# A change to a kernel

A Trainium2 kernel in Tile for eight cores. Each change is traced through the code before it is run; then its result is given, and at the end why.

## The inputs

From the reference program:

~~~python
kernel_name = 'mk_recurrent_d1_jaxref_r8_9edaf7'
_drawn_inputs = setup_float32
def setup_float32(seed: int=0):
    np.random.seed(seed)
    _w = jnp.asarray
    def _L0_attn_setup():
        import jax, jax.numpy as jnp
        import numpy as np
        import math
        B, S, D = (1, 256, 512)
        H, KV, HD = (32, 8, 128)
        GROUPS = H // KV
        SYS_LEN, IMG_LEN = (35, 72)
        ENH, SUP = (1.5, 0.5)
        ROPE_BASE = 10000.0
        def _rope_cos_sin(seq_len, dtype):
            inv_freq = 1.0 / ROPE_BASE ** (jnp.arange(0, HD, 2, dtype=jnp.float32) / HD)
            pos = jnp.arange(seq_len, dtype=jnp.float32)
            freqs = pos[:, None] * inv_freq[None, :]
            emb = jnp.concatenate([freqs, freqs], axis=-1)
            return (jnp.cos(emb).astype(dtype), jnp.sin(emb).astype(dtype))
        def _rotate_half(x):
            x1, x2 = (x[..., :HD // 2], x[..., HD // 2:])
            return jnp.concatenate([-x2, x1], axis=-1)
        key = jax.random.key(0)
        ks = jax.random.split(key, 5)
        scale = 0.02
        return {'hidden_states': jax.random.normal(ks[0], (B, S, D), dtype=jnp.float32), 'wq': jax.random.normal(ks[1], (H * HD, D), dtype=jnp.float32) * scale, 'wk': jax.random.normal(ks[2], (KV * HD, D), dtype=jnp.float32) * scale, 'wv': jax.random.normal(ks[3], (KV * HD, D), dtype=jnp.float32) * scale, 'wo': jax.random.normal(ks[4], (D, H * HD), dtype=jnp.float32) * scale}
    _L0_attn_in = _L0_attn_setup()
    def _L0_ffn_setup():
        import jax, jax.numpy as jnp
        import numpy as np
        LORA_SCALE = 16.0 / jnp.sqrt(16.0)
        TOP_K = 2
        key = jax.random.key(0)
        k1, k2, k3, k4 = jax.random.split(key, 4)
        B_, S, D, O, E, R = (4, 256, 512, 512, 4, 16)
        x = jax.random.normal(k1, (B_, S, D), dtype=jnp.float32)
        router_w = jax.random.normal(k2, (E, D), dtype=jnp.float32) * 0.02
        A = jax.random.normal(k3, (E, R, D), dtype=jnp.float32) * 0.02
        B = jax.random.normal(k4, (O,), dtype=jnp.float32)
        B = jax.random.normal(k4, (E, O, R), dtype=jnp.float32) * 0.02
        return {'x': x, 'router_w': router_w, 'A': A, 'B': B}
    _L0_ffn_in = _L0_ffn_setup()
    _d = {'L0_attn_hidden_states': _L0_attn_in['hidden_states'], 'L0_attn_wq': _L0_attn_in['wq'], 'L0_attn_wk': _L0_attn_in['wk'], 'L0_attn_wv': _L0_attn_in['wv'], 'L0_attn_wo': _L0_attn_in['wo'], 'L0_ffn_router_w': _L0_ffn_in['router_w'], 'L0_ffn_A': _L0_ffn_in['A'], 'L0_ffn_B': _L0_ffn_in['B']}
    _x0 = _d['L0_attn_hidden_states']
    _d['L0_attn_hidden_states'] = jax.random.normal(jax.random.fold_in(jax.random.key(0), 1), (8, 256, 512), dtype=_x0.dtype)
    del _x0
    return _d
def setup_float32(seed=0):
    import zlib
    import numpy as np
    out = dict(_drawn_inputs(seed))
    spreads = {}
    factors = {'L0_attn_wq': 8.0,
     'L0_attn_wk': 8.0,
     'L0_attn_wv': 8.0,
     'L0_attn_wo': 8.0,
     'L0_ffn_router_w': 8.0,
     'L0_ffn_A': 8.0,
     'L0_ffn_B': 8.0}
    for name, (base, spread) in spreads.items():
        noise = np.random.default_rng([zlib.crc32(name.encode()), seed]).standard_normal(out[name].shape)
        drawn = base * np.exp(spread * noise) if base else spread * noise
        out[name] = jnp.asarray(drawn.astype(out[name].dtype))
    for name, factor in factors.items():
        out[name] = (out[name] * factor).astype(out[name].dtype)
    return out
def setup_inputs():
    return {k: jnp.asarray(v).astype(jnp.bfloat16) for k, v in setup_float32(0).items()}
~~~

## The kernel

This version passes the check below.

~~~python
import numpy as np
from concourse import mybir
import concourse.bass as bass
from concourse import dve_ops
from concourse.libnrt import PhysicalAddress, get_dma_mask_from_physical, logical_to_physical_core_id
F32 = mybir.dt.float32
BF = mybir.dt.bfloat16
HF = mybir.dt.float16
ALU = mybir.AluOpType
ACT = mybir.ActivationFunctionType
AX = mybir.AxisListType
NG = 8
P = 128
ROWS = 107
NARM = 256
def input_shard_spec():
    return {"L0_attn_hidden_states": (("core_a", "core_b", "hbm"), None, None)}
def _tables():
    inv = 1.0 / 10000.0 ** (np.arange(0, 128, 2, dtype=np.float64) / 128)
    fr = np.arange(256, dtype=np.float64)[:, None] * inv[None]
    cos = np.concatenate([np.cos(fr), np.cos(fr)], -1).T
    sin = np.concatenate([np.sin(fr), -np.sin(fr)], -1).T
    ks = np.where(np.arange(256) < 35, 0.5, np.where(np.arange(256) < ROWS, 1.5, 1.0))
    ksb = np.broadcast_to(ks[None], (128, 256))
    a = np.concatenate([cos, sin, ksb], 1).astype(np.float16)
    q = np.arange(128)[:, None]
    k = np.arange(128)[None]
    tri = np.where(q >= k, 0.0, -1e30)
    mask = np.concatenate([np.zeros((128, 128)), tri], 1)
    sm = np.where(q >= ROWS, ks[None, :128], 1.0)
    e = np.arange(4)
    lo = np.broadcast_to((e[None, :] < e[:, None]).astype(np.float64).reshape(1, 16), (128, 16))
    b = np.concatenate([mask, sm, lo], 1).astype(np.float32)
    return np.ascontiguousarray(a), np.ascontiguousarray(b)
def kernel(tc, ins, outs):
    nc = tc.nc
    x = ins["L0_attn_hidden_states"]
    wq, wk, wv, wo = (ins["L0_attn_" + n] for n in ("wq", "wk", "wv", "wo"))
    rw, fA, fB = ins["L0_ffn_router_w"], ins["L0_ffn_A"], ins["L0_ffn_B"]
    out = outs[0]
    ta, tb = _tables()
    tabA = nc.inline_tensor(ta, name="tab_a")
    tabB = nc.inline_tensor(tb, name="tab_b")
    with tc.sbuf_pool(name="w", bufs=1) as wp, tc.sbuf_pool(name="act", bufs=2) as ap, \
            tc.psum_pool(name="acc", bufs=1) as pacc, tc.psum_pool(name="pp", bufs=2) as pp:
        GR = [(1, 2), (2, 4), (4, 6), (6, 8)]
        NB = [6, 10, 10, 10]
        R = [wp.tile([P, 8, n * 128], BF, name=f"R{p}") for p, n in enumerate(NB)]
        fin = wp.tile([P, 2, 8, 512], BF, name="fin")
        fz = fin[:].rearrange("p t r d -> p (t r d)")
        nc.gpsimd.memset(fz[:, 0:4096], 0.0)
        nc.vector.memset(fz[:, 4096:8192], 0.0)
        with tc.collective(replica_groups=[list(range(8))], shared_outs=[r[:] for r in R] + [fin[:, 0], fin[:, 1]], sems=6) as cc:
            xs = wp.tile([P, 2, 512], BF, name="xs")
            nc.sync.dma_start(out=xs[:], in_=x[0].rearrange("(j p) d -> p j d", p=P))
            pid = nc.sync.partition_id()
            wqg = wq.rearrange("(g r) d -> r g d", g=8)
            wog = wo.rearrange("r (g c) -> r g c", g=8)
            shq = wp.tile([P, 7, 256], BF, name="shq")
            sho = wp.tile([P, 7, 256], BF, name="sho")
            shk = wp.tile([P, 4, 128], BF, name="shk")
            shv = wp.tile([P, 4, 128], BF, name="shv")
            wk0 = wp.tile([P, 512], BF, name="wk0")
            wv0 = wp.tile([P, 512], BF, name="wv0")
            wq0 = wp.tile([P, 4, 512], BF, name="wq0")
            wo0 = wp.tile([P, 4, 512], BF, name="wo0")
            tA = wp.tile([P, 768], HF, name="tA")
            tB = wp.tile([P, 400], F32, name="tB")
            def share(eng, pid, lo, hi):
                hi_, lo_ = pid // 2, pid % 2
                eng.dma_start(out=shq[:, lo - 1:hi - 1], in_=wqg[bass.ds(hi_ * 128, 128), lo:hi, bass.ds(lo_ * 256, 256)])
                eng.dma_start(out=sho[:, lo - 1:hi - 1], in_=wog[bass.ds(hi_ * 128, 128), lo:hi, bass.ds(lo_ * 256, 256)])
                ck = (pid % 4) * 128
                for w_, s_ in ((wk, shk), (wv, shv)):
                    if lo == 1:
                        eng.dma_start(out=s_[:, 0], in_=w_[128:256, bass.ds(ck, 128)])
                    else:
                        w2 = w_[256:1024].rearrange("(q b r) d -> r b q d", b=2, r=128)
                        eng.dma_start(out=s_[:, 1:4], in_=w2[:, bass.ds(pid // 4, 1), :, bass.ds(ck, 128)].rearrange("r b q d -> r (b q) d"))
            nc.scalar.dma_start(out=wk0[:], in_=wk[0:128])
            nc.scalar.dma_start(out=wv0[:], in_=wv[0:128])
            wq0v = wq[0:512].rearrange("(h r) d -> r h d", h=4)
            nc.scalar.dma_start(out=wq0[:, 0:2], in_=wq0v[:, 0:2])
            nc.scalar.dma_start(out=wq0[:, 2:4], in_=wq0v[:, 2:4])
            nc.scalar.dma_start(out=tA[:], in_=tabA[:])
            share(nc.sync, pid, 1, 2)
            share(nc.sync, pid, 2, 8)
            nc.sync.dma_start(out=wo0[:], in_=wo[:, 0:512].rearrange("(o r) c -> r o c", o=4))
            nc.sync.dma_start(out=tB[:], in_=tabB[:])
            ar = wp.tile([68, 512], BF, name="ar")
            nc.sync.dma_start(out=ar[0:64], in_=fA.rearrange("e r d -> (e r) d"))
            nc.sync.dma_start(out=ar[64:68], in_=rw[:])
            bl = wp.tile([P, 16, 16], BF, name="bl")
            nc.sync.dma_start(out=bl[:], in_=fB.rearrange("e (o p) r -> p (e o) r", p=P))
            bn = wp.tile([P, 4, 4, 16], BF, name="bn")
            cosb = tA[:, 0:256].unsqueeze(1)
            sinb = tA[:, 256:512].unsqueeze(1)
            ksb = tA[:, 512:768]
            mask = tB[:, 0:256]
            smat = tB[:, 256:384]
            lowm = tB[:, 384:400]
            ident = wp.tile([P, P], BF, name="ident")
            nc.gpsimd.memset(ident[:], 0.0)
            nc.gpsimd.affine_select(out=ident[:], in_=ident[:], pattern=[[-1, P]], compare_op=ALU.not_equal, fill=1.0, base=0, channel_multiplier=1)
            identh = wp.tile([P, P], HF, name="identh")
            nc.vector.tensor_copy(identh[:], ident[:])
            mhalf = wp.tile([P, 2], F32, name="mhalf")
            nc.vector.memset(mhalf[:], -0.5)
            warm = wp.tile([P, 1], F32, name="warm")
            nc.scalar.activation(warm[:], mhalf[:, 0:1], ACT.Exp)
            st = wp.tile([P, 2, 6], F32, name="st")
            mv = wp.tile([P, 2, 2], F32, name="mv")
            rstd = wp.tile([P, 2], F32, name="rstd")
            xn = wp.tile([P, 2, 512], HF, name="xn")
            xT = wp.tile([P, 4, 256], HF, name="xT")
            def ln():
                for j in range(2):
                    nc.vector.bn_stats(st[:, j], xs[:, j])
                    nc.vector.bn_aggr(mv[:, j], st[:, j])
                nc.vector.tensor_scalar(out=rstd[:], in0=mv[:, :, 1], scalar1=1e-5, scalar2=None, op0=ALU.add)
                nc.gpsimd.tensor_tensor(rstd[:], rstd[:], mhalf[:], op=ALU.pow)
            def ln2():
                for j in range(2):
                    nc.vector.tensor_scalar(out=xn[:, j], in0=xs[:, j], scalar1=mv[:, j, 0:1], scalar2=rstd[:, j:j + 1], op0=ALU.subtract, op1=ALU.mult)
            def ln_t():
                xps = pp.tile([P, 4, 256], HF, tag="sc", name="xps")
                for j in range(2):
                    for i in range(4):
                        nc.tensor.transpose(xps[:, i, j * 128:(j + 1) * 128], xn[:, j, i * 128:(i + 1) * 128], identh[:])
                nc.vector.tensor_copy(xT[:], xps[:])
            def evac(eng, dst, src):
                if eng == "v":
                    nc.vector.tensor_copy(dst, src)
                else:
                    nc.scalar.copy(dst, src)
            def prep(p, lo_b, hi_b, tag, eng):
                lo, hi = GR[p]
                blocks = []
                for w_ in (shq, sho):
                    for g in range(lo, hi):
                        blocks += [w_[:, g - 1, 0:128], w_[:, g - 1, 128:256]]
                blocks += [shk[:, p], shv[:, p]]
                ps = pp.tile([P, (hi_b - lo_b) * 128], BF, tag=tag, name="wps")
                for i in range(lo_b, hi_b):
                    nc.tensor.transpose(ps[:, (i - lo_b) * 128:(i - lo_b + 1) * 128], blocks[i], ident[:])
                evac(eng, srcs[p][:, lo_b * 128:hi_b * 128], ps[:])
            def send(p):
                inc = cc.remote_dma_broadcast_einops(R[p][:], srcs[p][:], remote_sem=cc.sems[p], repeat="R p f -> S p R f")
                cc.wait_inc(cc.sems[p], inc, acquire=[R[p][:]])
            srcs = [wp.tile([P, n * 128], BF, name=f"src{p}") for p, n in enumerate(NB)]
            wkv0T = wp.tile([P, 8, 128], BF, name="wkv0T")
            wq0T = wp.tile([P, 4, 4, 128], BF, name="wq0T")
            wo0T = wp.tile([P, 4, 512], BF, name="wo0T")
            def own_kv(tag, eng):
                ps = pp.tile([P, 1024], BF, tag=tag, name="wps")
                for i in range(4):
                    nc.tensor.transpose(ps[:, i * 128:(i + 1) * 128], wk0[:, i * 128:(i + 1) * 128], ident[:])
                for i in range(4):
                    nc.tensor.transpose(ps[:, 512 + i * 128:512 + (i + 1) * 128], wv0[:, i * 128:(i + 1) * 128], ident[:])
                evac(eng, wkv0T[:].rearrange("p a b -> p (a b)"), ps[:])
            def own_q(hp, tag, eng):
                ps = pp.tile([P, 2, 4, 128], BF, tag=tag, name="wps")
                for hh in range(2):
                    for i in range(4):
                        nc.tensor.transpose(ps[:, hh, i], wq0[:, 2 * hp + hh, i * 128:(i + 1) * 128], ident[:])
                evac(eng, wq0T[:, 2 * hp:2 * hp + 2], ps[:])
            def own_o(hp, tag, eng):
                ps = pp.tile([P, 2, 512], BF, tag=tag, name="wps")
                for hh in range(2):
                    h = 2 * hp + hh
                    for o in range(4):
                        nc.tensor.transpose(ps[:, hh, o * 128:(o + 1) * 128], wo0[:, o, h * 128:(h + 1) * 128], ident[:])
                evac(eng, wo0T[:, 2 * hp:2 * hp + 2], ps[:])
            def loc(g):
                for p, (lo, hi) in enumerate(GR):
                    if lo <= g < hi:
                        return R[p], g - lo, hi - lo
            def wq_l(g, h, ki):
                if g == 0:
                    return wq0T[:, h, ki]
                r, gi, ng = loc(g)
                o = (2 * gi + ki % 2) * 128
                return r[:, 2 * h + ki // 2, o:o + 128]
            def wkv_l(g, ki, v):
                if g == 0:
                    return wkv0T[:, 4 * v + ki]
                r, gi, ng = loc(g)
                o = (4 * ng + v) * 128
                return r[:, 4 * gi + ki, o:o + 128]
            def wo_r(g, h):
                if g == 0:
                    return wo0T[:, h]
                r, gi, ng = loc(g)
                o = (2 * ng + 2 * gi + h % 2) * 128
                return r[:, bass.DynSlice(h // 2, 4, step=2), o:o + 128]
            s = [pacc.tile([P, 512], F32, name=f"s{t}") for t in range(2)]
            T = [dict() for _ in range(NG)]
            isq = -1.0 / np.sqrt(128.0)
            def proj_kv(g):
                d = T[g]
                raw = d["raw"] = ap.tile([P, 5, 256], HF, tag="raw", name="raw", bufs=2)
                v16 = d["v"] = ap.tile([P, 2, 128], HF, tag="v16", name="v16", bufs=4)
                kv = pp.tile([P, 512], F32, tag="pj", name="kv")
                for i in range(4):
                    nc.tensor.matmul(kv[:, 0:256], wkv_l(g, i, 0), xT[:, i], start=(i == 0), stop=(i == 3))
                for j in range(2):
                    for i in range(4):
                        nc.tensor.matmul(kv[:, 256 + j * 128:384 + j * 128], xT[:, i, j * 128:(j + 1) * 128], wkv_l(g, i, 1), start=(i == 0), stop=(i == 3))
                d["kv"] = kv
            def ev_kv(g):
                d = T[g]
                nc.scalar.copy(d["raw"][:, 0], d["kv"][:, 0:256])
                nc.scalar.copy(d["v"][:].rearrange("p a b -> p (a b)"), d["kv"][:, 256:512])
            def proj_q(g, hp):
                qp = T[g]["qp%d" % hp] = pp.tile([P, 2, 256], F32, tag="pj", name="qp")
                for hh in range(2):
                    for i in range(4):
                        nc.tensor.matmul(qp[:, hh], wq_l(g, 2 * hp + hh, i), xT[:, i], start=(i == 0), stop=(i == 3))
            def ev_q(g, hp):
                nc.scalar.copy(T[g]["raw"][:, 2 * hp + 1:2 * hp + 3], T[g]["qp%d" % hp][:])
            def rope_part(g, a, b, eng):
                d = T[g]
                raw = d["raw"]
                n = b - a
                if a == 0:
                    d["qk"] = ap.tile([P, 5, 256], HF, tag="qk", name="qk", bufs=3)
                    d["kp"] = ap.tile([P, 256], HF, tag="kp", name="kp", bufs=3)
                qk = d["qk"]
                t1 = ap.tile([P, n, 256], HF, tag="t1%d" % (n == 3), name="t1")
                t2 = ap.tile([P, n, 256], HF, tag="t2%d" % (n == 3), name="t2")
                nc.vector.tensor_tensor(t1[:], raw[:, a:b], cosb.to_broadcast([P, n, 256]), op=ALU.mult)
                nc.vector.tensor_tensor(t2[0:64], raw[64:128, a:b], sinb[64:128].to_broadcast([64, n, 256]), op=ALU.mult)
                nc.vector.tensor_tensor(t2[64:128], raw[0:64, a:b], sinb[0:64].to_broadcast([64, n, 256]), op=ALU.mult)
                eng.tensor_tensor(qk[:, a:b], t1[:], t2[:], op=ALU.add)
                if a == 0:
                    eng.tensor_tensor(d["kp"][:], qk[:, 0], ksb, op=ALU.mult)
            def rope(g, hp):
                rope_part(g, 0, 3, nc.gpsimd) if hp == 0 else rope_part(g, 3, 5, nc.gpsimd)
            def score0(g, tag="sc"):
                d = T[g]
                qk = d["qk"]
                d["mx"] = [ap.tile([P, 1], F32, tag=f"mx{i}", name=f"mx{i}", bufs=3) for i in range(8)]
                d["sums"] = ap.tile([P, 8], F32, tag="sums", name="sums", bufs=3)
                d["rinv"] = ap.tile([P, 8], F32, tag="rinv", name="rinv", bufs=3)
                d["pr"] = ap.tile([P, 4, 384], HF, tag="pr", name="pr", bufs=2)
                d["pn"] = ap.tile([P, 4, 384], HF, tag="pn", name="pn", bufs=2)
                d["sm"] = ap.tile([P, 4, 384], F32, tag="sm", name="sm", bufs=2)
                s0 = d["s0"] = pp.tile([P, 4, 128], F32, tag=tag, name="s0")
                for h in range(4):
                    nc.tensor.matmul(s0[:, h], qk[:, 1 + h, 0:128], qk[:, 0, 0:128], start=True, stop=True)
            def max0(g):
                d = T[g]
                s0 = d["s0"]
                nc.vector.tensor_tensor(s0[96:128, :, 0:ROWS], s0[96:128, :, 0:ROWS], smat[96:128, 0:ROWS].unsqueeze(1).to_broadcast([32, 4, ROWS]), op=ALU.mult)
                for h in range(4):
                    nc.vector.custom_op(dve_ops.TENSOR_TENSOR_REDUCE_ADD_MIN, out=d["sm"][:, h, 0:128], in0=s0[:, h], in1=mask[:, 128:256], s0=3e38, s1=isq, accum_out=d["mx"][h][:])
            def exp0(g, lo=0, hi=4):
                d = T[g]
                for h in range(lo, hi):
                    nc.scalar.activation(d["pr"][:, h, 0:128], d["sm"][:, h, 0:128], ACT.Exp, bias=d["mx"][h][:], scale=-1.0, accum_out=d["sums"][:, h:h + 1])
            def norm0(g, dve=False):
                d = T[g]
                nc.vector.reciprocal(d["rinv"][:, 0:4], d["sums"][:, 0:4])
                if dve:
                    for h in range(4):
                        nc.vector.tensor_scalar(out=d["pn"][:, h, 0:128], in0=d["pr"][:, h, 0:128], scalar1=d["rinv"][:, h:h + 1], scalar2=None, op0=ALU.mult)
                else:
                    nc.gpsimd.tensor_tensor(d["pn"][:, :, 0:128], d["pr"][:, :, 0:128], d["rinv"][:, 0:4].unsqueeze(2).to_broadcast([P, 4, 128]), op=ALU.mult)
            def score1(g, hp, tag="sc"):
                d = T[g]
                qk, kp = d["qk"], d["kp"]
                s1 = d["s1%d" % hp] = pp.tile([P, 2, 256], F32, tag=tag, name="s1")
                for hh in range(2):
                    nc.tensor.matmul(s1[:, hh], qk[:, 1 + 2 * hp + hh, 128:256], kp[:], start=True, stop=True)
            def max1(g, hp):
                d = T[g]
                s1 = d["s1%d" % hp]
                for hh in range(2):
                    h = 2 * hp + hh
                    nc.vector.custom_op(dve_ops.TENSOR_TENSOR_REDUCE_ADD_MIN, out=d["sm"][:, h, 128:384], in0=s1[:, hh], in1=mask, s0=3e38, s1=isq, accum_out=d["mx"][4 + h][:])
            def exp1(g, hp):
                d = T[g]
                for hh in range(2):
                    h = 2 * hp + hh
                    nc.scalar.activation(d["pr"][:, h, 128:384], d["sm"][:, h, 128:384], ACT.Exp, bias=d["mx"][4 + h][:], scale=-1.0, accum_out=d["sums"][:, 4 + h:5 + h])
            def norm1(g, hp, dve=False):
                d = T[g]
                a, b = 2 * hp, 2 * hp + 2
                nc.vector.reciprocal(d["rinv"][:, 4 + a:4 + b], d["sums"][:, 4 + a:4 + b])
                if dve:
                    for h in range(a, b):
                        nc.vector.tensor_scalar(out=d["pn"][:, h, 128:384], in0=d["pr"][:, h, 128:384], scalar1=d["rinv"][:, 4 + h:5 + h], scalar2=None, op0=ALU.mult)
                else:
                    nc.gpsimd.tensor_tensor(d["pn"][:, a:b, 128:384], d["pr"][:, a:b, 128:384], d["rinv"][:, 4 + a:4 + b].unsqueeze(2).to_broadcast([P, 2, 256]), op=ALU.mult)
            def pt_t(g, t, eng="v"):
                d = T[g]
                n = t + 1
                pt = d["pt"] = pp.tile([P, n, 4, 128], HF, tag="po", name="pt")
                for kt in range(n):
                    for h in range(4):
                        o = 0 if t == 0 else 128 + kt * 128
                        nc.tensor.transpose(pt[:, kt, h], d["pn"][:, h, o:o + 128], identh[:])
                pts = d["pts"] = ap.tile([P, n, 4, 128], HF, tag="pts" if t == 0 else "ptt", name="ptt", bufs=2 - t)
                evac(eng, pts[:], pt[:])
            def av_t(g, t):
                d = T[g]
                if "ob" not in d:
                    d["ob"] = ap.tile([P, 4, 256], HF, tag="ob", name="ob")
                ot = pp.tile([P, 4, 128], F32, tag="pj", name="ot")
                for kt in range(t + 1):
                    nc.tensor.matmul(ot[:], d["v"][:, kt], d["pts"][:, kt], start=(kt == 0), stop=(kt == t))
                nc.scalar.copy(d["ob"][:, :, t * 128:(t + 1) * 128], ot[:])
            def pt_(g, hp):
                d = T[g]
                pn = d["pn"]
                pt = d["pt"] = pp.tile([P, 2 * 384], HF, tag="po", name="pt")
                ptk0 = pt[:, 0:512].rearrange("p (h q) -> p h q", h=2)
                ptk1 = pt[:, 512:768].rearrange("p (h q) -> p h q", h=2)
                for hh in range(2):
                    h = 2 * hp + hh
                    nc.tensor.transpose(ptk0[:, hh, 0:128], pn[:, h, 0:128], identh[:])
                    nc.tensor.transpose(ptk0[:, hh, 128:256], pn[:, h, 128:256], identh[:])
                    nc.tensor.transpose(ptk1[:, hh], pn[:, h, 256:384], identh[:])
            def ev_pt(g, hp, eng="v"):
                d = T[g]
                pts = d["pts%d" % hp] = ap.tile([P, 2 * 384], HF, tag="pts", name="pts")
                evac(eng, pts[:], d["pt"][:])
            def av(g, hp):
                d = T[g]
                if hp == 0:
                    d["ob"] = ap.tile([P, 4, 256], HF, tag="ob", name="ob")
                pts, v16 = d["pts%d" % hp], d["v"]
                ot = d["ot"] = pp.tile([P, 2, 256], F32, tag="po", name="ot")
                nc.tensor.matmul(ot[:], v16[:, 0], pts[:, 0:512].rearrange("p (h q) -> p h q", h=2), start=True, stop=False)
                nc.tensor.matmul(ot[:, :, 128:256], v16[:, 1], pts[:, 512:768].rearrange("p (h q) -> p h q", h=2), start=False, stop=True)
            def ev_o(g, hp):
                nc.scalar.copy(T[g]["ob"][:, 2 * hp:2 * hp + 2], T[g]["ot"][:])
            def wout(g, hp, ts=(0, 1)):
                for h in (2 * hp, 2 * hp + 1):
                    for t in ts:
                        nc.tensor.matmul(s[t][:], T[g]["ob"][:, h, t * 128:(t + 1) * 128], wo_r(g, h), start=(g == 0 and h == 0), stop=(g == NG - 1 and h == 3))
            gsil = wp.tile([P, 2, 512], F32, name="gsil")
            arT = wp.tile([P, 4, 68], HF, name="arT")
            bT = wp.tile([64, 512], HF, name="bT")
            mid = wp.tile([P, 2, 68], F32, name="mid")
            ga = wp.tile([P, 2, 4, 4], F32, name="ga")
            gb = wp.tile([P, 2, 4, 4], F32, name="gb")
            rank = wp.tile([P, 2, 4], F32, name="rank")
            m1 = wp.tile([P, 2], F32, name="m1")
            ex = wp.tile([P, 2, 4], F32, name="ex")
            sm = wp.tile([P, 2], F32, name="sm")
            mg = wp.tile([P, 2, 64], HF, name="mg")
            mgT = wp.tile([64, 256], HF, name="mgT")
            def ffn_w():
                aps = pp.tile([P, 4, 68], BF, tag="pj", name="aps")
                for i in range(4):
                    nc.tensor.transpose(aps[:, i], ar[:, i * 128:(i + 1) * 128], ident[0:68, 0:68])
                nc.scalar.copy(arT[:], aps[:])
                bps = pp.tile([64, 512], BF, tag="sc", name="bps")
                for o in range(4):
                    nc.tensor.transpose(bps[:, o * 128:(o + 1) * 128], bn[:, o].rearrange("p e r -> p (e r)"), ident[:])
                nc.scalar.copy(bT[:], bps[:])
            def ffn_mid():
                mps = pp.tile([P, 2, 68], F32, tag="pj", name="mps")
                for t in range(2):
                    for i in range(4):
                        nc.tensor.matmul(mps[:, t], xT[:, i, t * 128:(t + 1) * 128], arT[:, i], start=(i == 0), stop=(i == 3))
                nc.scalar.copy(mid[:], mps[:])
            lg = mid[:, :, 64:68]
            tt = nc.vector.tensor_tensor
            gate = []
            for t in range(2):
                oth = mid[:, t, 64:68].unsqueeze(1).to_broadcast([P, 4, 4])
                me = mid[:, t, 64:68].unsqueeze(2).to_broadcast([P, 4, 4])
                gate.append(lambda t=t, oth=oth, me=me: tt(ga[:, t], oth, me, op=ALU.is_gt))
                gate.append(lambda t=t, oth=oth, me=me: tt(gb[:, t], oth, me, op=ALU.is_equal))
            gate.append(lambda: nc.vector.tensor_reduce(out=m1[:], in_=lg, axis=AX.X, op=ALU.max))
            gate.append(lambda: tt(gb[:], gb[:], lowm.rearrange("p (a b) -> p a b", a=4).unsqueeze(1).to_broadcast([P, 2, 4, 4]), op=ALU.mult))
            gate.append(lambda: tt(ex[:], lg, m1[:].unsqueeze(2).to_broadcast([P, 2, 4]), op=ALU.subtract))
            gate.append(lambda: tt(ga[:], ga[:], gb[:], op=ALU.add))
            gate.append(lambda: nc.scalar.activation(ex[:], ex[:], ACT.Exp))
            gate.append(lambda: nc.vector.tensor_reduce(out=rank[:], in_=ga[:], axis=AX.X, op=ALU.add))
            gate.append(lambda: nc.vector.scalar_tensor_tensor(ex[:], rank[:], 1.5, ex[:], op0=ALU.is_lt, op1=ALU.mult))
            gate.append(lambda: nc.vector.tensor_reduce(out=sm[:], in_=ex[:], axis=AX.X, op=ALU.add))
            gate.append(lambda: nc.vector.reciprocal(sm[:], sm[:]))
            gate.append(lambda: nc.vector.scalar_tensor_tensor(ex[:], ex[:], 2.0, sm[:].unsqueeze(2).to_broadcast([P, 2, 4]), op0=ALU.mult, op1=ALU.mult))
            for t in range(2):
                gate.append(lambda t=t: tt(mg[:, t].rearrange("p (e r) -> p e r", e=4), mid[:, t, 0:64].rearrange("p (e r) -> p e r", e=4), ex[:, t].unsqueeze(2).to_broadcast([P, 4, 16]), op=ALU.mult))
            def fill(n=1):
                for _ in range(n):
                    if gate:
                        gate.pop(0)()
            def ffn_g():
                gps = pp.tile([64, 256], HF, tag="pj", name="gps")
                for t in range(2):
                    nc.tensor.transpose(gps[:, t * 128:(t + 1) * 128], mg[:, t], identh[:])
                nc.scalar.copy(mgT[:], gps[:])
            def ffn_d(t):
                dp = pp.tile([P, 512], F32, tag="pj", name="dp")
                nc.tensor.matmul(dp[:], mgT[:, t * 128:(t + 1) * 128], bT[:], start=True, stop=True)
                nc.scalar.activation(gsil[:, t], dp[:], ACT.Tanh)
                nc.vector.scalar_tensor_tensor(gsil[:, t], gsil[:, t], 1.0, dp[:], op0=ALU.add, op1=ALU.mult)
            res = wp.tile([P, 2, 512], BF, name="res")
            def finish(t):
                nc.vector.tensor_tensor(gsil[:, t], s[t][:], gsil[:, t], op=ALU.mult)
                nc.vector.tensor_tensor(res[:, t], gsil[:, t], xs[:, t], op=ALU.add)
            def gather():
                for arm in tc.SwitchCoreId([mybir.EngineType.Pool], n=NARM):
                    rank = arm.logical % 8
                    chip = arm.logical - rank
                    me = arm.pa.phys
                    to = [logical_to_physical_core_id(chip + r, arm.node_id_4, trn_type="TRN2") for r in range(8)]
                    dst = PhysicalAddress.from_phys(to[0])
                    mask = get_dma_mask_from_physical(me, to[0])
                    total = sum(bin(get_dma_mask_from_physical(f, to[0])).count("1") for f in to)
                    for t in range(2):
                        cc.remote_dma(fin[:, t, rank], res[:, t], remote_sem=cc.sems[4 + t], pid=dst.pnc, routing_id=dst.rid, dma_engine_mask=mask)
                    if rank == 0:
                        for t in range(2):
                            cc.wait_inc(cc.sems[4 + t], total, acquire=[fin[:, t]])
            E = mybir.EngineType
            with tc.manual_schedule(engines={E.PE, E.Activation, E.DVE, E.Pool}):
                ln()
                own_kv("pj", "s")
                own_q(0, "sc", "s")
                ln2()
                ln_t()
                own_q(1, "pj", "s")
                prep(0, 0, 6, "po", "v")
                send(0)
                proj_kv(0)
                ev_kv(0)
                rope_part(0, 0, 1, nc.vector)
                proj_q(0, 0)
                ev_q(0, 0)
                rope_part(0, 1, 3, nc.vector)
                proj_q(0, 1)
                ev_q(0, 1)
                rope_part(0, 3, 5, nc.vector)
                prep(1, 0, 5, "po", "s")
                prep(1, 5, 10, "po", "s")
                send(1)
                own_o(0, "pj", "s")
                prep(2, 0, 5, "sc", "s")
                score0(0)
                max0(0)
                exp0(0)
                score1(0, 0)
                max1(0, 0)
                exp1(0, 0)
                prep(2, 5, 10, "po", "v")
                send(2)
                norm0(0)
                own_o(1, "po", "v")
                score1(0, 1)
                norm1(0, 0)
                max1(0, 1)
                exp1(0, 1)
                prep(3, 0, 5, "po", "v")
                prep(3, 5, 10, "po", "v")
                norm1(0, 1)
                nc.gpsimd.tensor_copy(bn[:], bl[:].rearrange("p (e o) r -> p o e r", e=4))
                send(3)
                proj_kv(1)
                ev_kv(1)
                pt_(0, 0)
                ev_pt(0, 0)
                proj_q(1, 0)
                ev_q(1, 0)
                pt_(0, 1)
                ev_pt(0, 1)
                rope(1, 0)
                proj_q(1, 1)
                ev_q(1, 1)
                av(0, 0)
                ev_o(0, 0)
                rope(1, 1)
                av(0, 1)
                ev_o(0, 1)
                wout(0, 0)
                ffn_w()
                wout(0, 1)
                ffn_mid()
                fill(4)
                score0(1)
                max0(1)
                exp0(1)
                score1(1, 0)
                max1(1, 0)
                proj_kv(2)
                ev_kv(2)
                exp1(1, 0)
                norm0(1)
                proj_q(2, 0)
                ev_q(2, 0)
                score1(1, 1)
                max1(1, 1)
                norm1(1, 0)
                exp1(1, 1)
                rope(2, 0)
                fill(1)
                proj_q(2, 1)
                ev_q(2, 1)
                rope_part(2, 3, 5, nc.vector)
                norm1(1, 1)
                fill(2)
                proj_kv(3)
                ev_kv(3)
                proj_q(3, 0)
                ev_q(3, 0)
                fill(2)
                rope(3, 0)
                proj_q(3, 1)
                ev_q(3, 1)
                for g in range(2, 6):
                    j = g + 2
                    score0(g)
                    max0(g)
                    score1(g, 0)
                    pt_(g - 1, 0)
                    ev_pt(g - 1, 0)
                    max1(g, 0)
                    exp0(g, 0, 2)
                    proj_kv(j)
                    ev_kv(j)
                    exp0(g, 2, 4)
                    proj_q(j, 0)
                    av(g - 1, 0)
                    ev_o(g - 1, 0)
                    exp1(g, 0)
                    ev_q(j, 0)
                    score1(g, 1)
                    rope(g + 1, 1)
                    norm0(g)
                    fill(2)
                    pt_(g - 1, 1)
                    ev_pt(g - 1, 1)
                    max1(g, 1)
                    wout(g - 1, 0)
                    norm1(g, 0)
                    fill(1)
                    av(g - 1, 1)
                    ev_o(g - 1, 1)
                    exp1(g, 1)
                    if g == 5:
                        norm1(g, 1)
                    rope(j, 0)
                    proj_q(j, 1)
                    ev_q(j, 1)
                    if g < 5:
                        norm1(g, 1)
                    wout(g - 1, 1)
                    if g == 3:
                        fill(99)
                        ffn_g()
                        ffn_d(0)
                    if g == 4:
                        ffn_d(1)
                score0(6)
                max0(6)
                score1(6, 0)
                pt_(5, 0)
                ev_pt(5, 0, "s")
                exp0(6)
                max1(6, 0)
                score1(6, 1, "pj")
                rope_part(7, 3, 5, nc.vector)
                av(5, 0)
                ev_o(5, 0)
                exp1(6, 0)
                norm0(6)
                pt_(5, 1)
                ev_pt(5, 1)
                max1(6, 1)
                score0(7)
                max0(7)
                av(5, 1)
                ev_o(5, 1)
                wout(5, 0)
                score1(7, 0, "pj")
                score1(7, 1)
                exp1(6, 1)
                norm1(6, 0)
                pt_t(6, 0)
                wout(5, 1)
                exp0(7)
                max1(7, 0)
                av_t(6, 0)
                norm1(6, 1)
                exp1(7, 0)
                max1(7, 1)
                norm0(7, True)
                wout(6, 0, (0,))
                wout(6, 1, (0,))
                pt_t(7, 0)
                pt_t(6, 1)
                exp1(7, 1)
                av_t(7, 0)
                av_t(6, 1)
                norm1(7, 0)
                norm1(7, 1, True)
                wout(7, 0, (0,))
                wout(7, 1, (0,))
                finish(0)
                pt_t(7, 1)
                wout(6, 0, (1,))
                wout(6, 1, (1,))
                av_t(7, 1)
                wout(7, 0, (1,))
                wout(7, 1, (1,))
                finish(1)
                gather()
        oo = out.rearrange("b (t p) d -> t p b d", p=P)
        for t in range(2):
            nc.sync.dma_start(out=oo[t], in_=fin[:, t])
~~~

## The check

Each version is built for the chip and then run in the instruction-level simulator with its race detector on. The run must end, and the outputs must be finite and agree with the reference within bounds. A version can fail by a data race, a semaphore race, a deadlock, NaN or inf, wrong values, a read of memory that it has not written, or a refusal by the build. The simulator fills memory that was never written with NaN and refuses most reads of bytes that still belong to an earlier tile. Tile gives a tile its slot at its first write; tiles of one tag take their slots in the order in which the code first writes them, while other ready work may be reordered; a deadlock over slots is found when the kernel is built.

## Change 1, to the kernel above

~~~diff
--- before.py
+++ after.py
@@ -47,61 +47,71 @@
         NB = [6, 10, 10, 10]
         R = [wp.tile([P, 8, n * 128], BF, name=f"R{p}") for p, n in enumerate(NB)]
         fin = wp.tile([P, 2, 8, 512], BF, name="fin")
+        ident = wp.tile([P, P], BF, name="ident")
+        nc.gpsimd.memset(ident[:], 0.0)
+        nc.gpsimd.affine_select(out=ident[:], in_=ident[:], pattern=[[-1, P]], compare_op=ALU.not_equal, fill=1.0, base=0, channel_multiplier=1)
         fz = fin[:].rearrange("p t r d -> p (t r d)")
         nc.gpsimd.memset(fz[:, 0:4096], 0.0)
         nc.vector.memset(fz[:, 4096:8192], 0.0)
         with tc.collective(replica_groups=[list(range(8))], shared_outs=[r[:] for r in R] + [fin[:, 0], fin[:, 1]], sems=6) as cc:
+            ep_cm = tc.sbuf_pool(name="early", bufs=1)
+            ep = ep_cm.__enter__()
             xs = wp.tile([P, 2, 512], BF, name="xs")
             nc.sync.dma_start(out=xs[:], in_=x[0].rearrange("(j p) d -> p j d", p=P))
             pid = nc.sync.partition_id()
             wqg = wq.rearrange("(g r) d -> r g d", g=8)
             wog = wo.rearrange("r (g c) -> r g c", g=8)
-            shq = wp.tile([P, 7, 256], BF, name="shq")
-            sho = wp.tile([P, 7, 256], BF, name="sho")
-            shk = wp.tile([P, 4, 128], BF, name="shk")
-            shv = wp.tile([P, 4, 128], BF, name="shv")
-            wk0 = wp.tile([P, 512], BF, name="wk0")
-            wv0 = wp.tile([P, 512], BF, name="wv0")
-            wq0 = wp.tile([P, 4, 512], BF, name="wq0")
-            wo0 = wp.tile([P, 4, 512], BF, name="wo0")
+            shq = ep.tile([P, 7, 256], BF, name="shq")
+            sho = ep.tile([P, 7, 256], BF, name="sho")
+            shk = ep.tile([P, 4, 128], BF, name="shk")
+            shv = ep.tile([P, 4, 128], BF, name="shv")
+            wk0 = ep.tile([P, 512], BF, name="wk0")
+            wv0 = ep.tile([P, 512], BF, name="wv0")
+            wq0 = ep.tile([P, 4, 512], BF, name="wq0")
+            wo0 = ep.tile([P, 4, 512], BF, name="wo0")
             tA = wp.tile([P, 768], HF, name="tA")
             tB = wp.tile([P, 400], F32, name="tB")
-            def share(eng, pid, lo, hi):
-                hi_, lo_ = pid // 2, pid % 2
-                eng.dma_start(out=shq[:, lo - 1:hi - 1], in_=wqg[bass.ds(hi_ * 128, 128), lo:hi, bass.ds(lo_ * 256, 256)])
-                eng.dma_start(out=sho[:, lo - 1:hi - 1], in_=wog[bass.ds(hi_ * 128, 128), lo:hi, bass.ds(lo_ * 256, 256)])
-                ck = (pid % 4) * 128
+            hi_, lo_, qd_, pr_ = pid // 2, pid % 2, pid % 4, pid // 4
+            sq, so, sk, sp2 = hi_ * 128, lo_ * 256, qd_ * 128, pr_ * 128
+            def share(p):
+                lo, hi = GR[p]
+                nc.sync.dma_start(out=shq[:, lo - 1:hi - 1], in_=wqg[bass.ds(sq, 128), lo:hi, bass.ds(so, 256)])
+                nc.sync.dma_start(out=sho[:, lo - 1:hi - 1], in_=wog[bass.ds(sq, 128), lo:hi, bass.ds(so, 256)])
                 for w_, s_ in ((wk, shk), (wv, shv)):
-                    if lo == 1:
-                        eng.dma_start(out=s_[:, 0], in_=w_[128:256, bass.ds(ck, 128)])
+                    if p == 0:
+                        nc.sync.dma_start(out=s_[:, 0], in_=w_[128:256, bass.ds(sk, 128)])
                     else:
-                        w2 = w_[256:1024].rearrange("(q b r) d -> r b q d", b=2, r=128)
-                        eng.dma_start(out=s_[:, 1:4], in_=w2[:, bass.ds(pid // 4, 1), :, bass.ds(ck, 128)].rearrange("r b q d -> r (b q) d"))
+                        nc.sync.dma_start(out=s_[:, p], in_=w_[bass.ds(sp2 + lo * 128, 128), bass.ds(sk, 128)])
             nc.scalar.dma_start(out=wk0[:], in_=wk[0:128])
             nc.scalar.dma_start(out=wv0[:], in_=wv[0:128])
             wq0v = wq[0:512].rearrange("(h r) d -> r h d", h=4)
             nc.scalar.dma_start(out=wq0[:, 0:2], in_=wq0v[:, 0:2])
             nc.scalar.dma_start(out=wq0[:, 2:4], in_=wq0v[:, 2:4])
             nc.scalar.dma_start(out=tA[:], in_=tabA[:])
-            share(nc.sync, pid, 1, 2)
-            share(nc.sync, pid, 2, 8)
-            nc.sync.dma_start(out=wo0[:], in_=wo[:, 0:512].rearrange("(o r) c -> r o c", o=4))
+            share(0)
+            share(1)
             nc.sync.dma_start(out=tB[:], in_=tabB[:])
+            share(2)
             ar = wp.tile([68, 512], BF, name="ar")
-            nc.sync.dma_start(out=ar[0:64], in_=fA.rearrange("e r d -> (e r) d"))
-            nc.sync.dma_start(out=ar[64:68], in_=rw[:])
             bl = wp.tile([P, 16, 16], BF, name="bl")
-            nc.sync.dma_start(out=bl[:], in_=fB.rearrange("e (o p) r -> p (e o) r", p=P))
             bn = wp.tile([P, 4, 4, 16], BF, name="bn")
+            def gate_load(tile_ap):
+                nc.gpsimd.memset(tile_ap, 0.0)
+            def load_wo0():
+                gate_load(wo0[0:1, 0, 0:2])
+                nc.sync.dma_start(out=wo0[:], in_=wo[:, 0:512].rearrange("(o r) c -> r o c", o=4))
+            def load_rest():
+                gate_load(shq[0:1, 5, 0:2])
+                share(3)
+                nc.sync.dma_start(out=ar[0:64], in_=fA.rearrange("e r d -> (e r) d"))
+                nc.sync.dma_start(out=ar[64:68], in_=rw[:])
+                nc.sync.dma_start(out=bl[:], in_=fB.rearrange("e (o p) r -> p (e o) r", p=P))
             cosb = tA[:, 0:256].unsqueeze(1)
             sinb = tA[:, 256:512].unsqueeze(1)
             ksb = tA[:, 512:768]
             mask = tB[:, 0:256]
             smat = tB[:, 256:384]
             lowm = tB[:, 384:400]
-            ident = wp.tile([P, P], BF, name="ident")
-            nc.gpsimd.memset(ident[:], 0.0)
-            nc.gpsimd.affine_select(out=ident[:], in_=ident[:], pattern=[[-1, P]], compare_op=ALU.not_equal, fill=1.0, base=0, channel_multiplier=1)
             identh = wp.tile([P, P], HF, name="identh")
             nc.vector.tensor_copy(identh[:], ident[:])
             mhalf = wp.tile([P, 2], F32, name="mhalf")
@@ -147,7 +157,7 @@
             def send(p):
                 inc = cc.remote_dma_broadcast_einops(R[p][:], srcs[p][:], remote_sem=cc.sems[p], repeat="R p f -> S p R f")
                 cc.wait_inc(cc.sems[p], inc, acquire=[R[p][:]])
-            srcs = [wp.tile([P, n * 128], BF, name=f"src{p}") for p, n in enumerate(NB)]
+            srcs = [(ep if p < 3 else wp).tile([P, n * 128], BF, name=f"src{p}") for p, n in enumerate(NB)]
             wkv0T = wp.tile([P, 8, 128], BF, name="wkv0T")
             wq0T = wp.tile([P, 4, 4, 128], BF, name="wq0T")
             wo0T = wp.tile([P, 4, 512], BF, name="wo0T")
@@ -304,12 +314,13 @@
                 evac(eng, pts[:], pt[:])
             def av_t(g, t):
                 d = T[g]
-                if "ob" not in d:
-                    d["ob"] = ap.tile([P, 4, 256], HF, tag="ob", name="ob")
+                obt(g)
                 ot = pp.tile([P, 4, 128], F32, tag="pj", name="ot")
                 for kt in range(t + 1):
                     nc.tensor.matmul(ot[:], d["v"][:, kt], d["pts"][:, kt], start=(kt == 0), stop=(kt == t))
                 nc.scalar.copy(d["ob"][:, :, t * 128:(t + 1) * 128], ot[:])
+                push(g, 0, (t,))
+                push(g, 1, (t,))
             def pt_(g, hp):
                 d = T[g]
                 pn = d["pn"]
@@ -327,18 +338,35 @@
                 evac(eng, pts[:], d["pt"][:])
             def av(g, hp):
                 d = T[g]
-                if hp == 0:
-                    d["ob"] = ap.tile([P, 4, 256], HF, tag="ob", name="ob")
+                obt(g)
                 pts, v16 = d["pts%d" % hp], d["v"]
                 ot = d["ot"] = pp.tile([P, 2, 256], F32, tag="po", name="ot")
                 nc.tensor.matmul(ot[:], v16[:, 0], pts[:, 0:512].rearrange("p (h q) -> p h q", h=2), start=True, stop=False)
                 nc.tensor.matmul(ot[:, :, 128:256], v16[:, 1], pts[:, 512:768].rearrange("p (h q) -> p h q", h=2), start=False, stop=True)
             def ev_o(g, hp):
                 nc.scalar.copy(T[g]["ob"][:, 2 * hp:2 * hp + 2], T[g]["ot"][:])
-            def wout(g, hp, ts=(0, 1)):
-                for h in (2 * hp, 2 * hp + 1):
-                    for t in ts:
-                        nc.tensor.matmul(s[t][:], T[g]["ob"][:, h, t * 128:(t + 1) * 128], wo_r(g, h), start=(g == 0 and h == 0), stop=(g == NG - 1 and h == 3))
+                push(g, hp)
+            done = [0, 0]
+            back = []
+            def w(n, ts=(0, 1)):
+                for _ in range(n):
+                    it = next((i for i in back if i[2] in ts), None)
+                    if it is None:
+                        return
+                    back.remove(it)
+                    g, h, t = it
+                    nc.tensor.matmul(s[t][:], T[g]["ob"][:, h, t * 128:(t + 1) * 128], wo_r(g, h), start=(done[t] == 0), stop=(done[t] == 4 * NG - 1))
+                    done[t] += 1
+            def push(g, hp, ts=(0, 1)):
+                back.extend((g, h, t) for h in (2 * hp, 2 * hp + 1) for t in ts)
+            def obt(g):
+                if "ob" not in T[g]:
+                    if g < 2:
+                        T[g]["ob"] = ap.tile([P, 4, 256], HF, tag="ob", name="ob")
+                    else:
+                        T[g]["ob"] = late["lp"].tile([P, 4, 256], HF, tag="obl", name="obl", bufs=6)
+                return T[g]["ob"]
+            late = {}
             gsil = wp.tile([P, 2, 512], F32, name="gsil")
             arT = wp.tile([P, 4, 68], HF, name="arT")
             bT = wp.tile([64, 512], HF, name="bT")
@@ -388,7 +416,7 @@
                 gate.append(lambda t=t: tt(mg[:, t].rearrange("p (e r) -> p e r", e=4), mid[:, t, 0:64].rearrange("p (e r) -> p e r", e=4), ex[:, t].unsqueeze(2).to_broadcast([P, 4, 16]), op=ALU.mult))
             def fill(n=1):
                 for _ in range(n):
-                    if gate:
+                    if gate and late.get("mid"):
                         gate.pop(0)()
             def ffn_g():
                 gps = pp.tile([64, 256], HF, tag="pj", name="gps")
@@ -428,6 +456,7 @@
                 own_q(1, "pj", "s")
                 prep(0, 0, 6, "po", "v")
                 send(0)
+                load_wo0()
                 proj_kv(0)
                 ev_kv(0)
                 rope_part(0, 0, 1, nc.vector)
@@ -440,53 +469,47 @@
                 prep(1, 0, 5, "po", "s")
                 prep(1, 5, 10, "po", "s")
                 send(1)
-                own_o(0, "pj", "s")
-                prep(2, 0, 5, "sc", "s")
+                prep(2, 0, 5, "pj", "s")
+                prep(2, 5, 10, "po", "s")
+                send(2)
+                load_rest()
                 score0(0)
                 max0(0)
                 exp0(0)
                 score1(0, 0)
                 max1(0, 0)
+                proj_kv(1)
                 exp1(0, 0)
-                prep(2, 5, 10, "po", "v")
-                send(2)
+                ev_kv(1)
                 norm0(0)
-                own_o(1, "po", "v")
                 score1(0, 1)
+                max1(0, 1)
+                proj_q(1, 0)
+                ev_q(1, 0)
                 norm1(0, 0)
-                max1(0, 1)
                 exp1(0, 1)
-                prep(3, 0, 5, "po", "v")
-                prep(3, 5, 10, "po", "v")
+                rope_part(1, 0, 3, nc.gpsimd)
+                proj_q(1, 1)
+                ev_q(1, 1)
                 norm1(0, 1)
-                nc.gpsimd.tensor_copy(bn[:], bl[:].rearrange("p (e o) r -> p o e r", e=4))
-                send(3)
-                proj_kv(1)
-                ev_kv(1)
+                rope_part(1, 3, 5, nc.vector)
+                own_o(0, "po", "s")
                 pt_(0, 0)
                 ev_pt(0, 0)
-                proj_q(1, 0)
-                ev_q(1, 0)
+                own_o(1, "pj", "v")
+                av(0, 0)
+                ev_o(0, 0)
                 pt_(0, 1)
                 ev_pt(0, 1)
-                rope(1, 0)
-                proj_q(1, 1)
-                ev_q(1, 1)
-                av(0, 0)
-                ev_o(0, 0)
-                rope(1, 1)
+                w(4)
+                score0(1)
+                max0(1)
                 av(0, 1)
                 ev_o(0, 1)
-                wout(0, 0)
-                ffn_w()
-                wout(0, 1)
-                ffn_mid()
-                fill(4)
-                score0(1)
-                max0(1)
                 exp0(1)
                 score1(1, 0)
                 max1(1, 0)
+                w(4)
                 proj_kv(2)
                 ev_kv(2)
                 exp1(1, 0)
@@ -498,17 +521,14 @@
                 norm1(1, 0)
                 exp1(1, 1)
                 rope(2, 0)
-                fill(1)
                 proj_q(2, 1)
                 ev_q(2, 1)
                 rope_part(2, 3, 5, nc.vector)
                 norm1(1, 1)
-                fill(2)
                 proj_kv(3)
                 ev_kv(3)
                 proj_q(3, 0)
                 ev_q(3, 0)
-                fill(2)
                 rope(3, 0)
                 proj_q(3, 1)
                 ev_q(3, 1)
@@ -536,7 +556,7 @@
                     pt_(g - 1, 1)
                     ev_pt(g - 1, 1)
                     max1(g, 1)
-                    wout(g - 1, 0)
+                    w(4)
                     norm1(g, 0)
                     fill(1)
                     av(g - 1, 1)
@@ -549,12 +569,22 @@
                     ev_q(j, 1)
                     if g < 5:
                         norm1(g, 1)
-                    wout(g - 1, 1)
-                    if g == 3:
+                    if g == 2:
+                        prep(3, 0, 5, "po", "s")
+                        prep(3, 5, 10, "po", "v")
+                        nc.gpsimd.tensor_copy(bn[:], bl[:].rearrange("p (e o) r -> p o e r", e=4))
+                        send(3)
+                        ffn_w()
+                        ffn_mid()
+                        late["mid"] = True
+                        ep_cm.__exit__(None, None, None)
+                        lp_cm = tc.sbuf_pool(name="late", bufs=1, reuse_waits="tile")
+                        late["lp"] = lp_cm.__enter__()
+                    if g == 4:
                         fill(99)
                         ffn_g()
                         ffn_d(0)
-                    if g == 4:
+                    if g == 5:
                         ffn_d(1)
                 score0(6)
                 max0(6)
@@ -565,6 +595,7 @@
                 max1(6, 0)
                 score1(6, 1, "pj")
                 rope_part(7, 3, 5, nc.vector)
+                w(4)
                 av(5, 0)
                 ev_o(5, 0)
                 exp1(6, 0)
@@ -572,17 +603,18 @@
                 pt_(5, 1)
                 ev_pt(5, 1)
                 max1(6, 1)
+                w(4)
                 score0(7)
                 max0(7)
                 av(5, 1)
                 ev_o(5, 1)
-                wout(5, 0)
+                w(4, (0,))
                 score1(7, 0, "pj")
                 score1(7, 1)
                 exp1(6, 1)
                 norm1(6, 0)
                 pt_t(6, 0)
-                wout(5, 1)
+                w(4, (0,))
                 exp0(7)
                 max1(7, 0)
                 av_t(6, 0)
@@ -590,8 +622,7 @@
                 exp1(7, 0)
                 max1(7, 1)
                 norm0(7, True)
-                wout(6, 0, (0,))
-                wout(6, 1, (0,))
+                w(8, (0,))
                 pt_t(7, 0)
                 pt_t(6, 1)
                 exp1(7, 1)
@@ -599,17 +630,15 @@
                 av_t(6, 1)
                 norm1(7, 0)
                 norm1(7, 1, True)
-                wout(7, 0, (0,))
-                wout(7, 1, (0,))
+                w(99, (0,))
                 finish(0)
                 pt_t(7, 1)
-                wout(6, 0, (1,))
-                wout(6, 1, (1,))
+                w(99)
                 av_t(7, 1)
-                wout(7, 0, (1,))
-                wout(7, 1, (1,))
+                w(99)
                 finish(1)
                 gather()
+            lp_cm.__exit__(None, None, None)
         oo = out.rearrange("b (t p) d -> t p b d", p=P)
         for t in range(2):
             nc.sync.dma_start(out=oo[t], in_=fin[:, t])
~~~

### Trace

1. Hunks in order.
- `ident` and its two Pool instructions move ahead of the collective.
- New pool `early` (`ep`) takes `shq sho shk shv wk0 wv0 wq0 wo0` and `src0..src2`.
- `share(p)` loads one group per call. `load_wo0` and `load_rest` put a two-element Pool memset in front of late DMAs.
- `wout` becomes the list `back` with `push` and `w`; `start`/`stop` come from `done[t]`.
- `obt` takes `ob` from `ap` for g<2, else from a later pool `late`, tag `obl`, 6 slots.
- `fill` is gated by `late["mid"]`.
- The schedule is rearranged: send(2) moves earlier, and prep(3), send(3) and the ffn preparation move to the end of g=2, where `early` closes and `late` opens.
- The tail uses `w(...)`, and `lp_cm` closes after the manual schedule.

2. Does `share(p)` fetch the same rows? Formerly `w2` took row 256 + q·256 + b·128 + r, with b = pid//4 and slot 1+q. Now slot p reads from `sp2 + lo * 128`, with lo = 2, 4, 6: 256, 512, 768 plus (pid//4)·128. These agree, with q = p−1. For p=0 the source is rows 128:256, as before. `shq[:, lo-1:hi-1]` covers 0, 1:3, 3:5, 5:7, which is all seven. Shapes are [128,128] into `s_[:, p]`. The columns `sk` equal the old `ck`.

3. Can a gate memset destroy loaded data? `gate_load(wo0[0:1, 0, 0:2])` is traced before the only DMA into `wo0`, whose range covers it; Tile orders that WAW with a semaphore. `gate_load(shq[0:1, 5, 0:2])` hits index 5, which only `share(3)` writes (5:7), afterwards. Each DMA overwrites the zeros. Pool writes SBUF, bf16, start partition 0: legal.

4. Is each late load written before its first reader in the trace? `wo0` is loaded after send(0), while own_o(0) comes after rope of group 1. `ar`, `bl` and `shq[:,5:7]` come in `load_rest` after send(2). Their readers prep(3), the `bn` copy and `ffn_w` stand at the end of g=2. `ffn_w` reads `bn` after the copy that writes it. Every read has a traced writer.

5. Does any proj use R before a send? proj_kv(1) needs R0 (send(0) precedes). proj_kv(2) and proj_kv(3) need R1, sent before score0(0). At g=2, j=4 needs R2; at g=3, j=5 needs R2. At g=4, j=6 needs R3, and send(3) closes g=2. Could the cores block one another on R3? Nothing ahead of send(3) waits on sems[3] on any core, so every core reaches its broadcast. No cycle.

6. PSUM slots: pj, sc and po have two each, plus two accumulators: eight banks. With engines in code order, it is enough that a tile two later is written after the older one's last read in code.
- Opening: prep(2) is po/pj with immediate evacuation. score0(0) is sc, read by max0(0); score1(0,0) is sc, read by max1(0,0); score1(0,1) reuses score0's slot after max0.
- pj: proj_kv(1) is followed by ev_kv(1) before proj_q(1,0), and each later pj evacuates before two more come.
- po: own_o(0), pt_(0,0), av(0,0), pt_(0,1), av(0,1), each evacuated before the next but one.
- End of g=2: prep(3) takes two po after ev_o(1,1). `bps` in sc needs score1(2,0) released, and max1(2,0) is earlier. `aps` and `mps` in pj follow ev_q(4,1).
- Tail: order of the pp tiles is unchanged.
No later reader blocks an earlier writer.

7. SBUF slots after reordering. `raw` has 2: ev_kv(2) reuses raw(0), whose rope is done; ev_kv(3) reuses raw(1), whose last reader `rope_part(1, 3, 5, nc.vector)` is earlier; ev_kv(4) follows `rope_part(2, 3, 5, ...)`. `qk` has 3: rope(3,0) reuses qk(0), last read by score1(0,1). `v16` has 4: v(4) reuses v(0), finished by av(0,1). `pn` has 2: norm0(2) reuses pn(0), finished by pt_(0,1). All close in code order.

8. Count of `w`. ev_o(0,0) pushes 4, w(4) drains; ev_o(0,1) likewise. g=2: push 4, w(4), push 4: 4 left. g=3: 8, 4, 8. g=4: 12, 8, 12. g=5: 16, 12, 16. Tail: w(4) 12, ev_o(5,0) 16, w(4) 12, ev_o(5,1) 16, of which 8 have t=0 since pushes alternate t. Two `w(4, (0,))` drain those 8. av_t(6,0) adds 4, w(8,(0,)) takes them. av_t(7,0) adds 4, `w(99, (0,))` takes them: t=0 totals 32, and the last carries stop. Then t=1 has 8 + 4 from av_t(6,1), drained by w(99), plus 4 from av_t(7,1): 32. finish(0) and finish(1) follow their last matmul.

9. Does `start=(done[t] == 0)` keep the accumulation sound? The PSUM page says a starting matmul clears the written bits of its whole bank on the quadrants written. s0 and s1 have separate banks and one start each, on the first issued item (g=0, h=0). Order of the rest does not matter to the sum. While DVE reads s[0] in finish(0), PE writes only s[1]: another bank, no collision.

10. Is an `ob` overwritten while deferred matmuls still need it? g=0,1 use the two `ob` slots once each. g=2..7 use six `obl` slots, one each. No reuse, so no slot wait. obt(2) is first called at g=3, after `late["lp"]` is set.

11. Late memory over early memory: can ob(2) overwrite bytes still read? `early` holds 7168 + 4096 + 8192 + 6656 = 26112 bytes; `late` needs 6·2048 = 12288. If laid in creation order, it falls on shq, sho, shk, shv, wk0, wv0 and part of wq0. Their last readers are PE transposes in prep(3), own_kv, own_q, all traced before the exit. Under `reuse_waits="tile"` the new tiles still wait on tile releases, which Tile makes depend on all accessors. src0..src2 are read by remote broadcasts; how their local completion is tracked is not printed, but the send is a traced reader of the tile, and src3, the latest one, stays in `wp`. Peak space does not grow: tiles only change pools.

12. Gates: `fill` does nothing until `mid` exists, so no read of unwritten `mid`. g=3 runs 3 gates, g=4 runs 3, then fill(99) empties them in list order before ffn_g reads `mg`. ffn_d(0) at g=4 and ffn_d(1) at g=5 precede finish.

13. Pool exits nest: `early` closes before `late` opens, and `late` closes inside the collective. `lp_cm` is bound in the loop at g=2. Names such as `w`, `done`, `sk` shadow nothing used later.

14. Weighing: no fault found. The riskiest new access is the `obl` tiles' first write over the closed `early` pool; waits on the traced readers, which `reuse_waits="tile"` keeps, close it, leaving only the broadcasts' release unseen. A pass is expected.

Verdict before the run: it passes the check (chance of passing: 82 in 100).

### Result

The version passed the check.

## Why change 1 passed

A near version read memory that it had not written, or went out of bounds:

~~~text
concourse.bass_interp.WorkerFailure: Worker process crashed during simulation: 1 (exit code 1), 2 (exit code 1), 3 (exit code 1), 4 (exit code 1), 5 (exit code 1), 6 (exit code 1), 7 (exit code 1), 8 (exit code 1)
Worker 1 raised RuntimeError: Attempt to read data for sbuf tensor mid_182 (id: 44) accessed memory that's uninitialized
(The other workers' errors are in this exception's `raised`, and on stderr.)
~~~

From that version to this one:

~~~diff
--- before.py
+++ after.py
@@ -48,4 +48,7 @@
         R = [wp.tile([P, 8, n * 128], BF, name=f"R{p}") for p, n in enumerate(NB)]
         fin = wp.tile([P, 2, 8, 512], BF, name="fin")
+        ident = wp.tile([P, P], BF, name="ident")
+        nc.gpsimd.memset(ident[:], 0.0)
+        nc.gpsimd.affine_select(out=ident[:], in_=ident[:], pattern=[[-1, P]], compare_op=ALU.not_equal, fill=1.0, base=0, channel_multiplier=1)
         fz = fin[:].rearrange("p t r d -> p (t r d)")
         nc.gpsimd.memset(fz[:, 0:4096], 0.0)
@@ -110,7 +113,4 @@
             smat = tB[:, 256:384]
             lowm = tB[:, 384:400]
-            ident = wp.tile([P, P], BF, name="ident")
-            nc.gpsimd.memset(ident[:], 0.0)
-            nc.gpsimd.affine_select(out=ident[:], in_=ident[:], pattern=[[-1, P]], compare_op=ALU.not_equal, fill=1.0, base=0, channel_multiplier=1)
             identh = wp.tile([P, P], HF, name="identh")
             nc.vector.tensor_copy(identh[:], ident[:])
@@ -417,5 +417,5 @@
             def fill(n=1):
                 for _ in range(n):
-                    if gate:
+                    if gate and late.get("mid"):
                         gate.pop(0)()
             def ffn_g():
@@ -577,4 +577,5 @@
                         ffn_w()
                         ffn_mid()
+                        late["mid"] = True
                         ep_cm.__exit__(None, None, None)
                         lp_cm = tc.sbuf_pool(name="late", bufs=1, reuse_waits="tile")
~~~

The fragile place is the gate list. The first gates read `mid`, whose only writer is `nc.scalar.copy(mid[:], mps[:])` in `ffn_mid()`. In the passing kernel `ffn_mid()` stood before the first `fill(4)`. The change moves it to the end of the trip g=2, yet that trip still calls `fill(2)` and `fill(1)` earlier.

The new line `if gate and late.get("mid"):` makes those two calls, which would pop three gates, do nothing, and `late["mid"] = True` is set only after `ffn_mid()` has been traced. All 16 gates therefore follow the write: 3 at g=3, 3 at g=4, then `fill(99)` takes the other 10 ahead of `ffn_g()`.

The near version tests only `if gate:`. Its `fill(2)` at g=2 issues `ga` and `gb` comparisons on `mid[:, 0, 64:68]`, and the message names `mid_182` as uninitialized. The deciding rule is the checker's: VectorE may not read never-written bytes. The dependencies that Tile adds here can only tie a read to a writer traced before it.

The other risk, `late` over the closed `early` pool, holds likely because Tile, also under `reuse_waits="tile"`, adds waits on the readers of the same bytes traced before the exit. The pools' placement is not printed, and the near version does not test it.

The trace in hindsight. The forecast was right. Step 12 decided it: "`fill` does nothing until `mid` exists", with counts that recompute (3, 3, then 10 of 16). Step 14 nevertheless ranks the `obl` tiles as riskiest, while the near version fell at `mid`.

Step 9 is false in "PE writes only s[1]": after `finish(0)` PE also writes the `pt` tile of `pt_t(7, 1)` and the `ot` tile of `av_t(7, 1)`. Those are live tiles in other banks, so its conclusion stands.

Step 11 rested on unseen builder placement for "If laid in creation order", and on unprinted completion of the broadcasts reading `src0` to `src2`. Its reason "tiles only change pools" is also false: `obl` adds six slots of 2048 bytes, which have to fit in the bytes that `early` frees. The pass settles that the build found space and that the detector reported nothing there; it settles nothing about the chip.

To carry over. When a producer such as `ffn_mid()` is moved later in a hand-written schedule, list each call that can issue one of its readers, including queued ones such as `fill`, and check that none is traced before the write.
